# Conditioned transformer block: normalised-QK softmax attention, projection and tanh-GELU MLP

A Trainium2 kernel in raw Bass, and a series of changes to it. Each change is traced through the code, then its result is given.

The kernel runs four phases, `qkv_phase`, `attention_phase`, `proj_phase` and `mlp_phase`, which hand data on through the DRAM scratches `qkv_s`, `o_s` and `x1_s`. Inside each phase the engines run separate instruction streams in one `nc.Block`, ordered against each other by semaphores, most of whose counts grow with the block index. `iterate` peels the first and last trip of each loop, and two-slot buffers such as `h_hi[:, r]`, `w1_raw[:, slot]` and `x1[:, r]` let the preparation of block `i + 1` overlap the matmuls of block `i`. Most large matmuls split each operand into an F32R high part and a remainder and accumulate three products in PSUM. In the MLP, step `k` of 18 pairs one `fc1` group, one `gelu` call on ScalarE, one remainder on VectorE and one `fc2` accumulation, while SP streams the `w1` weights.

## The inputs

The reference program's inputs, by name, type and shape:

~~~text
x: float32 [2, 2048, 576]
cond_1152: float32 [2, 576]
L0_cond_g1: float32 [1]
L0_cond_g2: float32 [1]
L0_cond_qkv_w: float32 [1728, 576]
L0_cond_qkv_b: float32 [1728]
L0_cond_qg: float32 [1]
L0_cond_kg: float32 [1]
L0_cond_proj_w: float32 [576, 576]
L0_cond_proj_b: float32 [576]
L0_cond_fc1_w: float32 [2304, 576]
L0_cond_fc1_b: float32 [2304]
L0_cond_fc2_w: float32 [576, 2304]
L0_cond_fc2_b: float32 [576]
L0_cond_ada_w: float32 [3456, 576]
L0_cond_ada_b: float32 [3456]
~~~

## The kernel

This version passes the check below. Parts that the changes do not touch are left out, as marked.

~~~python
from contextlib import ExitStack
import concourse.bass as bass
import numpy as np
from concourse import mybir
F32 = mybir.dt.float32
F32R = mybir.dt.float32r
ACT = mybir.ActivationFunctionType
ALU = mybir.AluOpType
AX = mybir.AxisListType
P = 128
B, N, D = 2, 2048, 576
H, HD = 16, 36
F = 4 * D
KC = 5
KR = 116
DP = KC * KR
BLK = 512
NIT = N // BLK
TPB = BLK // P
NT = N // P
FC = F // P
PAIRS = H // 2
PW = 3 * 2 * HD
QK = 2 * 2 * HD
PKW = 3 * HD + 2
PKS = 112
VW = 64 + HD + 1
EPS = 1e-12
SHIFT_MSA, SCALE_MSA, GATE_MSA, SHIFT_MLP, SCALE_MLP, GATE_MLP = range(6)
def wait(eng, sem, value):
    if isinstance(value, int) and value <= 0:
        return
    eng.wait_ge(sem, value)
def iterate(eng, count, body):
    body(0, True, False)
    with eng.Fori(1, count - 1) as it:
        body(it, False, False)
    body(count - 1, False, True)
def f32(ap):
    return ap.bitcast(F32)
def build(nc, xT, cT, ada, adab, wqkv, qkvb, wp, pb, w1, f1b, w2, f2b, gains, outT):
    qkv_s = nc.dram_tensor("qkv_scratch", (B * NT, P, PAIRS * PW), F32, kind="Internal").ap()
    o_s = nc.dram_tensor("o_scratch", (B * NT, P, D), F32, kind="Internal").ap()
    x1_s = nc.dram_tensor("x1_scratch", (KR, KC, B * N), F32, kind="Internal").ap()
    with ExitStack() as ctx:
        ps = ctx.enter_context(nc.psum_tensor("ps", [P, 8, 512], F32))
        def sb(stack, name, shape, dt=F32):
            return stack.enter_context(nc.sbuf_tensor(name, shape, dt))
# ... lines 49 to 66 left out
def qkv_phase(nc, ctx, sb, ps, xT, cT, ada, adab, wqkv, qkvb, pb, f1b, f2b, gains, qkv_s,
              ident, ones, mod, gate_b, gain, qscale, bound, bound_hi, pb_t, f2b_t, f1b_t):
    PIECE = 2 * PW
    NP = PAIRS // 2
    with ExitStack() as st:
        def sem(name):
            return ctx.enter_context(nc.semaphore("a_" + name))
# ... lines 74 to 108 left out
        MODB, RB = ps[0:KR, 5, :], ps[0:KR, 4, :]
        with nc.Block() as block:
# ... lines 111 to 148 left out
            def _(pool):
                pool.memset(ident[:], 0.0).then_inc(setup, 1)
                pool.wait_ge(setup, 1)
                pool.affine_select(out=ident[:], in_=ident[:], compare_op=ALU.not_equal, fill=1.0, base=0,
                                   pattern=[[-1, P]], channel_multiplier=1).then_inc(ident_done, 1)
            def prep_act(act, i, r, part):
                if part == 0:
                    act.wait_ge(x_ld[r], 16 * (i // B + 1) if isinstance(i, int) else 8 * (i - r) + 16)
# ... lines 157 to 164 left out
                else:
# ... lines 166 to 172 left out
                    act.activation(h_hi[:, r], tmp[:], ACT.Copy).then_inc(hhi_done, 1)
            def prep_dve(dve, i, r, part):
                if part == 0:
                    dve.wait_ge(sq_done, 2 * (i + 1))
                    dve.tensor_tensor(h_lo[:, r], tmp[:], f32(h_hi[:, r]), ALU.subtract).then_inc(sqlo_done, 1)
                elif part == 1:
                    dve.wait_ge(nrm_done, i + 1)
                    dve.tensor_scalar(rb[0:KR], rb[0:KR], EPS, None, ALU.max).then_inc(r_max, 1)
                    dve.wait_ge(r_max, i + 1)
                    dve.reciprocal(rb[0:KR], rb[0:KR]).then_inc(r_rec, 1)
                    dve.wait_ge(r_rec, i + 1)
                    dve.tensor_scalar(rb[0:KR], rb[0:KR], float(D) ** 0.5, gain[0:KR, 0:1], ALU.mult,
                                      ALU.mult).then_inc(r_done, 1)
                    dve.wait_ge(r_done, i + 1)
                    dve.tensor_tensor(tmp[:], xb[:, r], rb[0:KR, :].unsqueeze(1).to_broadcast([KR, KC, BLK]),
                                      ALU.mult).then_inc(xr_done, 1)
                else:
                    dve.wait_ge(hhi_done, i + 1)
                    dve.tensor_tensor(h_lo[:, r], tmp[:], f32(h_hi[:, r]), ALU.subtract).then_inc(hlo_done, 1)
            @block.scalar
            def _(act):
                act.wait_ge(c_ld, 16)
                act.activation(c_e[:], c_t[:], ACT.Exp, scale=-1.0).then_inc(c_exp, 1)
                prep_act(act, 0, 0, 0)
                for q in range(NP):
                    act.wait_ge(w_ld, 16 * (q + 1))
                    act.activation(w_hi[:, :, q * PIECE:(q + 1) * PIECE], w_raw[:], ACT.Copy).then_inc(whi_done, 1)
                    if q == 0:
                        prep_act(act, 0, 0, 1)
                    if q == 1:
                        prep_act(act, 0, 0, 3)
                def tile(i, t):
                    tt = TPB * i + t
                    act.wait_ge(evac_done, 2 * tt + 2)
                    wait(act, red_done, tt)
                    act.activation(sqb[:], stage[:, t % 2, :, 0:QK], ACT.Square).then_inc(sqt_done, 1)
                    act.wait_ge(red_done, tt + 1)
                    act.activation(rt[:], ssb[:], ACT.Sqrt).then_inc(rt_done, 1)
                def body(it, first, last):
                    for r in range(B):
                        i = B * it + r
                        more = not (last and r == 1)
                        if more:
                            prep_act(act, i + 1, 1 - r, 0)
                        tile(i, 0)
                        tile(i, 1)
                        if more:
                            prep_act(act, i + 1, 1 - r, 1)
                            prep_act(act, i + 1, 1 - r, 2)
                        tile(i, 2)
                        tile(i, 3)
                iterate(act, NIT, body)
                act.wait_ge(mod_add, 2)
                for g in (GATE_MSA, GATE_MLP):
                    act.activation(mod[:, g], mod[:, g], ACT.Tanh).then_inc(tanh_done, 1)
            @block.vector
            def _(dve):
                dve.memset(ones32[:], 1.0).then_inc(ones_done, 1)
                dve.wait_ge(ones_done, 1)
                dve.tensor_copy(ones[:], ones32[:]).then_inc(ones_done, 1)
# ... lines 233 to 237 left out
                dve.tensor_tensor(c_s[:], c_t[:], c_e[:], ALU.mult).then_inc(c_silu, 1)
                prep_dve(dve, 0, 0, 0)
                dve.wait_ge(gain_ld, 64)
                dve.tensor_scalar(qscale[:], gain[:, 2:3], gain[:, 3:4], float(HD) ** 0.5, ALU.mult,
# ... lines 242 to 258 left out
                for q in range(NP):
# ... lines 260 to 262 left out
                    if q == 0:
                        prep_dve(dve, 0, 0, 1)
                        modulation(0, 2, 1)
                    if q == 1:
                        prep_dve(dve, 0, 0, 2)
                dve.wait_ge(bias_ld, 16)
                def scale(tt, t):
                    dve.wait_ge(rt_done, tt + 1)
                    dve.tensor_scalar(rt[:], rt[:], EPS, None, ALU.max).then_inc(t_max, 1)
                    dve.wait_ge(t_max, tt + 1)
                    dve.reciprocal(rt[:], rt[:]).then_inc(t_rec, 1)
                    dve.wait_ge(t_rec, tt + 1)
                    dve.tensor_scalar(rt[:, :, 0:2], rt[:, :, 0:2], qscale[:, 0:1], None, ALU.mult).then_inc(t_scl, 1)
                    dve.wait_ge(t_scl, tt + 1)
                    qk = stage[:, t % 2, :, 0:QK].rearrange("p a (h d) -> p a h d", d=HD)
                    dve.tensor_tensor(qk, qk, rt[:].unsqueeze(3).to_broadcast([P, PAIRS, 4, HD]),
                                      ALU.mult).then_inc(scale_done, 1)
                def tile(it, i, r, t, first):
                    tt = TPB * i + t
                    for h in range(2):
                        dve.wait_ge(qkv_mm, 2 * tt + h + 1)
                        if not (first and r == 0 and t < 2):
                            dve.wait_ge(st_dma[t % 2], 16 * (2 * i + t // 2))
                        dve.tensor_tensor(stage[:, t % 2, 4 * h:4 * h + 4].rearrange("p (n a) c -> p n (a c)", a=2),
                                          ps[:, 2 * h:2 * h + 2, 0:PIECE],
                                          bias[:, 2 * h * PIECE:(2 * h + 2) * PIECE].rearrange("p (n c) -> p n c", n=2),
                                          ALU.add).then_inc(evac_done, 1)
                    if not (first and r == 0 and t == 0):
                        scale(tt - 1, t + 1)
                    dve.wait_ge(sqt_done, tt + 1)
                    dve.tensor_reduce(ssb[:], sqb[:].rearrange("p a (h d) -> p a h d", d=HD), AX.X, ALU.add).then_inc(red_done, 1)
                def body(it, first, last):
                    for r in range(B):
                        i = B * it + r
                        more = not (last and r == 1)
                        for t in range(TPB):
                            tile(it, i, r, t, first)
                            if more and t < 3:
                                prep_dve(dve, i + 1, 1 - r, t)
                iterate(dve, NIT, body)
                scale(B * N // P - 1, 1)
                modulation(2, 6, 2)
                dve.wait_ge(late_ld, 48)
                dve.wait_ge(tanh_done, 2)
                for j, (g, b_t) in enumerate(((GATE_MSA, pb_t), (GATE_MLP, f2b_t))):
                    dve.tensor_tensor(gate_b[:, j], mod[:, g], b_t[:].unsqueeze(2).to_broadcast([KR, KC, B]),
                                      ALU.mult).then_inc(mod_done, 1)
            @block.tensor
            def _(pe):
                def modulate(s):
                    pe.wait_ge(aw_ld[s % 2], 16 * (s // 2 + 1))
                    for m in range(KC):
                        col = (s * KC + m) * B
                        for k in range(KC):
                            mm = pe.matmul(MODB[:, col:col + B], aw[:, s % 2, k, m * KR:(m + 1) * KR], c_s[:, k],
                                           start=k == 0, stop=k == KC - 1)
                    mm.then_inc(mod_mm, 1)
                def sum_squares(i, r):
                    pe.wait_ge(sqlo_done, i + 1)
                    wait(pe, nrm_done, i)
                    for k in range(KC):
                        for n, part in enumerate((h_hi, h_lo)):
                            mm = pe.matmul(RB, ones[0:KR, 0:KR], part[:, r, k], start=k == 0 and n == 0,
                                           stop=k == KC - 1 and n == 1)
                    mm.then_inc(ss_done, 1)
# ... lines 328 to 332 left out
                def tile(i, r, t, first):
                    tt = TPB * i + t
                    cols = slice(t * P, (t + 1) * P)
                    for h in range(2):
                        if first and r == 0 and t == 0:
                            pe.wait_ge(wlo_done, 2 * h + 2)
                        if not (first and r == 0 and t == 0):
                            pe.wait_ge(evac_done, 2 * tt + h - 1)
                        for k in range(KC):
                            for n, (a, w) in enumerate(((h_hi, w_hi), (h_hi, w_lo), (h_lo, w_hi))):
                                for q in (2 * h, 2 * h + 1):
                                    mm = pe.matmul(ps[:, q, 0:PIECE], a[:, r, k, cols], w[:, k, q * PIECE:(q + 1) * PIECE],
                                                   start=k == 0 and n == 0, stop=k == KC - 1 and n == 2)
                        mm.then_inc(qkv_mm, 1)
                def body(it, first, last):
                    for r in range(B):
                        i = B * it + r
                        pe.wait_ge(hlo_done, i + 1)
                        for t in range(TPB):
                            tile(i, r, t, first)
                            if t == 1 and not (last and r == 1):
                                sum_squares(i + 1, 1 - r)
                iterate(pe, NIT, body)
                for s in range(2, 6):
                    modulate(s)
def attention_phase(nc, ctx, sb, ps, qkv_s, o_s, w2, ident, bound, bound_hi, w2_hi, w2_lo):
    C = NIT
    with ExitStack() as st:
        def sem(name):
            return ctx.enter_context(nc.semaphore("b_" + name))
        pair = sb(st, "pair", [P, B, NT, PW])
        kT = sb(st, "kT", [PKW, B, 2, N], F32R)
        qT = sb(st, "qT", [PKW, 2, 2, BLK], F32R)
        vp = sb(st, "vp", [P, B, NT, VW])
        prob = sb(st, "prob", [P, 2, 2 * BLK])
        qpack = sb(st, "qpack", [P, TPB, 2, PKS], F32R)
        kpack = sb(st, "kpack", [P, TPB, 2, PKS], F32R)
        osb = sb(st, "osb", [VW, BLK])
        rl = sb(st, "rl", [P, TPB, 2])
        ofin = sb(st, "ofin", [P, 2, TPB, 2, HD])
        w2_raw = sb(st, "w2_raw", [P, 2, DP])
        cst = sb(st, "cst", [P, TPB, 2, 2])
        pair_ld = [sem(f"pair_ld{j}") for j in range(B)]
        w2_ld = [sem(f"w2_ld{j}") for j in range(2)]
        vzero, cst_done, rows_done = sem("vzero"), sem("cst_done"), sem("rows_done")
        q_hi, q_pack, k_hi, k_pack = sem("q_hi"), sem("q_pack"), sem("k_hi"), sem("k_pack")
        tp, qT_done, kT_done, v_done = sem("tp"), sem("qT_done"), sem("kT_done"), sem("v_done")
        s_mm, exp_done, pv_mm = sem("s_mm"), sem("exp_done"), sem("pv_mm")
        o_evac, ot_mm, rl_done, o_fin = sem("o_evac"), sem("ot_mm"), sem("rl_done"), sem("o_fin")
        o_dma = [sem(f"o_dma{j}") for j in range(2)]
        w2hi_done, w2lo_done = sem("w2hi_done"), sem("w2lo_done")
        TP, OT = ps[0:PKW, 6, :], ps[:, 7, :].rearrange("p (t c) -> p t c", t=TPB)
        NU = B * PAIRS * C
        with nc.Block() as block:
            @block.sync
            def _(sp):
                def load(it, r):
                    sp.dma_start(pair[:, r], qkv_s[r * NT:(r + 1) * NT, :, bass.ds(PW * it, PW)]
                                 .rearrange("t p c -> p t c")).then_inc(pair_ld[r], 16)
                def store(it, r, c):
                    u = C * (B * it + r) + c
                    sp.wait_ge(o_fin, u + 1)
                    sp.dma_start(o_s[r * NT + TPB * c:r * NT + TPB * (c + 1), :, bass.ds(2 * HD * it, 2 * HD)]
                                 .rearrange("t p c -> p t c"),
                                 ofin[:, c % 2].rearrange("p t h d -> p t (h d)")).then_inc(o_dma[c % 2], 16)
# ... lines 398 to 412 left out
            def _(pool):
                pool.memset(vp[:], 0.0).then_inc(vzero, 1)
                pool.wait_ge(vzero, 1)
                for r in range(B):
                    for h in range(2):
                        pool.memset(vp[:, r, :, 64 * h + HD:64 * h + HD + 1], 1.0).then_inc(vzero, 1)
                pool.wait_ge(vzero, 5)
                for k in range(2):
                    pool.dma_start(w2_raw[:, k], w2[:, k]).then_inc(w2_ld[k], 16)
                def take_v(it, r, first):
                    g = B * it + r
                    pool.wait_ge(pair_ld[r], 16 * (it + 1))
                    if not first:
                        pool.wait_ge(pv_mm, NT * C * (g - 1))
                    for h in range(2):
                        c = QK + h * HD
                        for half in (slice(0, NT // 2), slice(NT // 2, NT)):
                            pool.tensor_scalar(vp[:, r, half, 64 * h:64 * h + HD], pair[:, r, half, c:c + HD], 1.0, None,
                                               ALU.mult).then_inc(v_done, 1)
                take_v(0, 0, True)
# ... lines 433 to 440 left out
                        pool.dma_start(w2_raw[:, k % 2], w2[:, k + 2]).then_inc(w2_ld[k % 2], 16)
                for it in range(1, PAIRS):
                    for r in range(B):
                        take_v(it, r, False)
            @block.scalar
            def _(act):
                def body(it, first, last):
                    for r in range(B):
                        for c in range(C):
                            for kt in range(NT):
                                s = NT * (C * (B * it + r) + c) + kt
                                act.wait_ge(s_mm, s + 1)
                                if not (first and r == 0 and c == 0 and kt < 2):
                                    act.wait_ge(pv_mm, s - 1)
                                j = kt % 2
                                act.activation(prob[:, j], ps[:, 2 * j:2 * j + 2, :].rearrange("p a b -> p (a b)"),
                                               ACT.Exp).then_inc(exp_done, 1)
                iterate(act, PAIRS, body)
            @block.vector
            def _(dve):
                dve.memset(cst[:], 1.0).then_inc(cst_done, 1)
                dve.wait_ge(cst_done, 1)
                dve.tensor_copy(kpack[:, :, :, 3 * HD:PKW], cst[:]).then_inc(rows_done, 1)
                for j in range(2):
                    dve.tensor_scalar(qpack[:, :, :, 3 * HD + j:3 * HD + j + 1], cst[:, :, :, 0:1],
                                      f32(bound_hi[:, j:j + 1]), None, ALU.mult).then_inc(rows_done, 1)
                def pack_q(it, r, c):
                    n = C * (B * it + r) + c
                    dve.wait_ge(pair_ld[r], 16 * (it + 1))
                    src = pair[:, r, TPB * c:TPB * (c + 1), 0:2 * HD].rearrange("p t (h d) -> p t h d", d=HD)
                    dve.tensor_copy(qpack[:, :, :, 0:HD], src).then_inc(q_hi, 1)
                    dve.tensor_copy(qpack[:, :, :, HD:2 * HD], src)
                    dve.wait_ge(q_hi, n + 1)
                    dve.tensor_tensor(qpack[:, :, :, 2 * HD:3 * HD], src, f32(qpack[:, :, :, 0:HD]), ALU.subtract).then_inc(q_pack, 1)
# ... lines 475 to 482 left out
                def q_out(slot, h, group):
                    dve.wait_ge(tp, group + 1)
                    dve.tensor_copy(qT[:, slot, h], TP).then_inc(qT_done, 1)
                def k_out(r, h, c, group):
                    dve.wait_ge(tp, group + 1)
                    dve.tensor_copy(kT[:, r, h, BLK * c:BLK * (c + 1)], TP).then_inc(kT_done, 1)
                def take_o(u, slot, early):
                    dve.wait_ge(pv_mm, NT * (u + 1))
                    if not early:
                        dve.wait_ge(ot_mm, u)
                    dve.tensor_copy(osb[:], ps[0:VW, 4 + slot, :]).then_inc(o_evac, 1)
                def finish_o(u, slot, early):
                    dve.wait_ge(ot_mm, u + 1)
# ... lines 496 to 546 left out
            def _(pe):
                def turn(pack, h, t, mark):
                    mm = pe.transpose(TP[:, t * P:(t + 1) * P], f32(pack[:, t, h, 0:PKW]), ident[:])
                    if mark:
                        mm.then_inc(tp, 1)
                def scores(r, c, kt, u):
                    if kt == 0:
                        pe.wait_ge(qT_done, 2 * (u + 1))
                    if c == 0 and kt % TPB == 0:
                        pe.wait_ge(kT_done, 2 * u + 2 * (kt // TPB + 1))
                    j = kt % 2
                    for h in range(2):
# ... lines 559 to 570 left out
                for h in range(2):
# ... lines 572 to 575 left out
                    for t in range(TPB):
                        turn(qpack, h, t, t == TPB - 1)
                for kt in range(2):
                    scores(0, 0, kt, 0)
                def turn_o(u):
                    pe.wait_ge(o_evac, u + 1)
                    if not (isinstance(u, int) and u == 0):
                        pe.wait_ge(o_fin, u)
                    for t in range(TPB):
                        mm = pe.transpose(OT[:, t, 0:VW], osb[:, t * P:(t + 1) * P], ident[0:VW, 0:VW])
                    mm.then_inc(ot_mm, 1)
                def body(it, first, last):
                    for r in range(B):
                        final = last and r == 1
                        for c in range(C):
                            u = C * (B * it + r) + c
                            for kt in range(NT):
                                s = NT * u + kt
                                pe.wait_ge(exp_done, s + 1)
                                if kt + 2 < NT:
                                    scores(r, c, kt + 2, u)
                                elif c + 1 < C:
                                    scores(r, c + 1, kt + 2 - NT, u + 1)
                                elif not final:
                                    scores(1 - r, 0, kt + 2 - NT, u + 1)
                                group, t = divmod(kt, TPB)
                                if group < 2:
                                    if not (final and c == C - 1):
# ... lines 604 to 609 left out
                                elif not final:
# ... lines 611 to 614 left out
                                        else:
                                            pe.wait_ge(kT_done, 2 * C + 2 * u + 1)
                                    turn(kpack, group - 2, t, t == TPB - 1)
                                if kt == 3 and not (first and r == 0 and c == 0):
                                    turn_o(u - 1)
                                if kt == 0:
                                    if c == 0:
                                        pe.wait_ge(v_done, 4 * (B * it + r) + 4)
                                    if not (first and r == 0 and c < 2):
                                        pe.wait_ge(o_evac, u - 1)
                                O = ps[:, 4 + c % 2, :]
                                j = kt % 2
                                pe.matmul(O[0:64], vp[:, r, kt, 0:64], prob[:, j, 0:BLK], start=kt == 0, stop=kt == NT - 1)
                                pe.matmul(O[64:VW], vp[:, r, kt, 64:VW], prob[:, j, BLK:2 * BLK], start=kt == 0,
                                          stop=kt == NT - 1).then_inc(pv_mm, 1)
                iterate(pe, PAIRS, body)
                turn_o(NU - 1)
def proj_phase(nc, ctx, sb, ps, o_s, xT, wp, x1_s, ident, mod, gate_b):
    with ExitStack() as st:
        def sem(name):
            return ctx.enter_context(nc.semaphore("c_" + name))
        ob = sb(st, "ob", [P, B, TPB, DP])
        xb = sb(st, "cxb", [KR, B, KC, BLK])
        wp_raw = sb(st, "wp_raw", [KR, KC, DP])
        wp_hi = sb(st, "wp_hi", [KR, KC, DP], F32R)
        wp_lo = sb(st, "wp_lo", [KR, KC, DP], F32R)
# ... lines 641 to 650 left out
        NB = B * NIT
        with nc.Block() as block:
            @block.sync
            def _(sp):
                sp.dma_start(wp_raw[:], wp).then_inc(wp_ld, 16)
                sp.wait_ge(pad_done, 1)
                def load_o(it, r):
                    sp.dma_start(ob[:, r, :, 0:D], o_s[bass.ds(r * NT + TPB * it, TPB)]
                                 .rearrange("t p c -> p t c")).then_inc(o_ld[r], 16)
                def load_x(it, r):
                    sp.dma_start(xb[:, r], xT[:, :, bass.ds(r * N + BLK * it, BLK)]).then_inc(x_ld[r], 16)
# ... lines 662 to 679 left out
            def _(act):
                act.wait_ge(wp_ld, 16)
                act.activation(wp_hi[:], wp_raw[:], ACT.Copy).then_inc(whi_done, 1)
                def turn_hi(i, r, k):
                    act.wait_ge(tp, KC * i + k + 1)
                    act.activation(o_hi[:, r, k], ps[0:KR, (r + k) % 2, :], ACT.Copy).then_inc(hi_done, 1)
                for k in range(KC):
                    turn_hi(0, 0, k)
                def body(it, first, last):
                    for r in range(B):
                        i = B * it + r
                        for m in range(KC):
                            j = (KC * r + m) % 2
                            act.wait_ge(proj_mm, KC * i + m + 1)
                            if not (first and r == 0 and m < 2):
                                act.wait_ge(x1_done, KC * i + m - 1)
                            act.activation(gated[:, j], ps[0:KR, 2 + j, :], ACT.Identity, bias=gate_b[:, 0, m, r:r + 1],
                                           scale=mod[:, GATE_MSA, m, r:r + 1]).then_inc(gate_done, 1)
                            if not (last and r == 1):
# ... lines 699 to 701 left out
            def _(dve):
# ... lines 703 to 705 left out
                def turn_lo(i, r, k):
                    dve.wait_ge(hi_done, KC * i + k + 1)
                    dve.tensor_tensor(o_lo[:, r, k], ps[0:KR, (r + k) % 2, :], f32(o_hi[:, r, k]),
                                      ALU.subtract).then_inc(lo_done, 1)
                for k in range(KC):
# ... lines 711 to 724 left out
            def _(pe):
                def turn(it, i, r, k, early):
                    if k == 0:
                        pe.wait_ge(o_ld[r], 16 * (it + 1))
                    if not (early and k < 2):
                        pe.wait_ge(lo_done, KC * i + k - 1)
                    for t in range(TPB):
                        mm = pe.transpose(ps[0:KR, (r + k) % 2, t * P:(t + 1) * P],
                                          ob[:, r, t, k * KR:(k + 1) * KR], ident[:])
                    mm.then_inc(tp, 1)
# ... lines 735 to 737 left out
                def body(it, first, last):
                    for r in range(B):
                        i = B * it + r
                        pe.wait_ge(lo_done, KC * (i + 1))
                        for m in range(KC):
                            j = (KC * r + m) % 2
                            if not (first and r == 0 and m < 2):
                                pe.wait_ge(gate_done, KC * i + m - 1)
                            for k in range(KC):
                                for n, (w, a) in enumerate(((wp_hi, o_hi), (wp_lo, o_hi), (wp_hi, o_lo))):
                                    mm = pe.matmul(ps[0:KR, 2 + j, :], w[:, k, m * KR:(m + 1) * KR], a[:, r, k],
                                                   start=k == 0 and n == 0, stop=k == KC - 1 and n == 2)
                            mm.then_inc(proj_mm, 1)
                            if not (last and r == 1):
                                turn(it + r, i + 1, 1 - r, m, False)
                iterate(pe, NIT, body)
def mlp_phase(nc, ctx, sb, ps, x1_s, w1, outT, ones, mod, gate_b, gain, f1b_t, w2_hi, w2_lo):
    K_SQ, K_SS, K_REC, K_H = 3, 8, 9, 12
    with ExitStack() as st:
        def sem(name):
            return ctx.enter_context(nc.semaphore("d_" + name))
        x1 = sb(st, "x1", [KR, B, KC, BLK])
        tmp = sb(st, "dtmp", [KR, KC, BLK])
        rb = sb(st, "drb", [KR, BLK])
        h_hi = sb(st, "dh_hi", [KR, B, KC, BLK], F32R)
        h_lo = sb(st, "dh_lo", [KR, B, KC, BLK], F32R)
        w1_raw = sb(st, "w1_raw", [KR, 2, KC, P])
        w1_hi = sb(st, "w1_hi", [KR, 2, KC, P], F32R)
        w1_lo = sb(st, "w1_lo", [KR, 2, KC, P], F32R)
        act32 = sb(st, "act32", [P, 2, BLK])
# ... lines 768 to 779 left out
        NB = B * NIT
        RB = ps[0:KR, 7, :]
        with nc.Block() as block:
            @block.sync
            def _(sp):
                def load_w1(k, slot, count):
                    wait(sp, w1lo_done, count - 1)
                    wait(sp, w1hi_done, count - 1)
                    sp.dma_start(w1_raw[:, slot], w1[k]).then_inc(w1_ld[slot], 16)
                sp.dma_start(x1[:, 0], x1_s[:, :, 0:BLK]).then_inc(x_ld[0], 16)
                load_w1(0, 0, 0)
                load_w1(1, 1, 0)
                sp.dma_start(x1[:, 1], x1_s[:, :, N:N + BLK]).then_inc(x_ld[1], 16)
                def body(it, first, last):
                    for r in range(B):
                        i = B * it + r
                        for k in range(FC):
                            if not (last and r == 1 and k + 2 >= FC):
                                load_w1((k + 2) % FC, k % 2, FC * i + k + 2)
                            if k == 1 and not (first and r == 0) and not (last and r == 1):
                                sp.wait_ge(out_dma[1 - r], 16 * (it + r))
                                sp.dma_start(x1[:, 1 - r], x1_s[:, :, bass.ds((1 - r) * N + BLK * (it + r), BLK)]
                                             ).then_inc(x_ld[1 - r], 16)
                iterate(sp, NIT, body)
                for r in range(B):
                    sp.wait_ge(out_dma[r], 16 * NIT)
            def act_square(act, it, i, r, m):
                if m == 0:
                    act.wait_ge(x_ld[r], 16 * (it + 1))
                    wait(act, hlo_done, KC * i)
                    wait(act, fc1_mm, FC * (i - 1))
                act.activation(tmp[:, m], x1[:, r, m], ACT.Square).then_inc(sq_done, 1)
                act.activation(h_hi[:, r, m], x1[:, r, m], ACT.Square).then_inc(sqhi_done, 1)
            def act_norm(act, i):
                act.wait_ge(ss_done, i + 1)
                wait(act, xr_done, KC * i)
                act.activation(rb[:], RB, ACT.Sqrt).then_inc(nrm_done, 1)
            def act_h(act, i, r, m):
                act.wait_ge(xr_done, KC * i + m + 1)
                act.activation(tmp[:, m], tmp[:, m], ACT.Identity, bias=mod[:, SHIFT_MLP, m, r:r + 1],
                               scale=mod[:, SCALE_MLP, m, r:r + 1]).then_inc(aff_done, 1)
                act.wait_ge(aff_done, KC * i + m + 1)
                act.activation(h_hi[:, r, m], tmp[:, m], ACT.Copy).then_inc(hhi_done, 1)
            @block.scalar
            def _(act):
                def split_w1(slot, count, it, fours, k):
                    act.wait_ge(w1_ld[slot], 16 * fours)
                    wait(act, fc1_mm, count - 1)
                    act.activation(w1_hi[:, slot], w1_raw[:, slot], ACT.Copy).then_inc(w1hi_done, 1)
                for m in range(KC):
                    act_square(act, 0, 0, 0, m)
                split_w1(0, 0, 0, 1, 0)
                split_w1(1, 1, 0, 1, 1)
# ... lines 833 to 835 left out
                def gelu(i, k, early):
                    j, slot = FC * i + k, k % 2
                    act.wait_ge(fc1_mm, j + 1)
                    if not early:
                        act.wait_ge(alo_done, j - 1)
                    act.activation(act32[:, slot], ps[:, 5 + slot, :], ACT.Gelu_apprx_tanh, bias=f1b_t[:, k:k + 1])
                    if not early:
                        act.wait_ge(fc2_mm, j - 1)
                    act.activation(a_hi[:, slot], ps[:, 5 + slot, :], ACT.Gelu_apprx_tanh,
                                   bias=f1b_t[:, k:k + 1]).then_inc(gelu_done, 1)
                def gates(i, r, early):
                    act.wait_ge(fc2_mm, FC * (i + 1))
                    for m in range(KC):
                        n = KC * i + m
                        if not (early and m < 2):
                            act.wait_ge(out_done, n - 1)
                        act.activation(gated[:, (r + m) % 2], ps[0:KR, m, :], ACT.Identity,
                                       bias=gate_b[:, 1, m, r:r + 1], scale=mod[:, GATE_MLP, m, r:r + 1]).then_inc(gate_done, 1)
                def body(it, first, last):
                    for r in range(B):
                        i = B * it + r
                        more = not (last and r == 1)
                        for k in range(FC):
                            gelu(i, k, first and r == 0 and k < 2)
                            if k == 0 and not (first and r == 0):
                                gates(i - 1, 1 - r, first and r == 1)
                            if k == 1 and not (first and r == 0):
                                act.wait_ge(out_done, KC * i)
                                act.dma_start(outT[:, :, bass.ds((1 - r) * N + BLK * (it + r - 1), BLK)],
                                              x1[:, 1 - r]).then_inc(out_dma[1 - r], 16)
                            if more or k + 2 < FC:
                                j = FC * i + k + 2
                                split_w1(k % 2, j, it, FC // 2 * i + k // 2 + 2, k)
                            if more:
                                if K_SQ <= k < K_SQ + KC:
                                    act_square(act, it + r, i + 1, 1 - r, k - K_SQ)
                                if k == K_SS:
                                    act_norm(act, i + 1)
                                if K_H <= k < K_H + KC:
                                    act_h(act, i + 1, 1 - r, k - K_H)
                iterate(act, NIT, body)
                gates(NB - 1, 1, False)
                act.wait_ge(out_done, KC * NB)
                act.dma_start(outT[:, :, 2 * N - BLK:2 * N], x1[:, 1]).then_inc(out_dma[1], 16)
            @block.vector
            def _(dve):
                def square_lo(i, r, m):
                    dve.wait_ge(sqhi_done, KC * i + m + 1)
                    dve.tensor_tensor(h_lo[:, r, m], tmp[:, m], f32(h_hi[:, r, m]), ALU.subtract).then_inc(sqlo_done, 1)
                def reciprocal(i, part):
                    half = slice(part * BLK // 2, (part + 1) * BLK // 2)
                    if part == 0:
                        dve.wait_ge(nrm_done, i + 1)
                        dve.tensor_scalar(rb[:], rb[:], EPS, None, ALU.max).then_inc(r_max, 1)
                        dve.wait_ge(r_max, i + 1)
                    dve.reciprocal(rb[:, half], rb[:, half]).then_inc(r_rec, 1)
                    if part == 1:
                        dve.wait_ge(r_rec, 2 * i + 2)
                        dve.tensor_scalar(rb[:], rb[:], float(D) ** 0.5, gain[0:KR, 1:2], ALU.mult, ALU.mult).then_inc(r_done, 1)
                def normed(i, r, m):
                    if m == 0:
                        dve.wait_ge(r_done, i + 1)
                    dve.tensor_tensor(tmp[:, m], x1[:, r, m], rb[:], ALU.mult).then_inc(xr_done, 1)
                def h_low(i, r, m):
                    dve.wait_ge(hhi_done, KC * i + m + 1)
                    dve.tensor_tensor(h_lo[:, r, m], tmp[:, m], f32(h_hi[:, r, m]), ALU.subtract).then_inc(hlo_done, 1)
                def split_w1(slot, count):
                    dve.wait_ge(w1hi_done, count + 1)
                    dve.tensor_tensor(w1_lo[:, slot], w1_raw[:, slot], f32(w1_hi[:, slot]), ALU.subtract).then_inc(w1lo_done, 1)
                for m in range(KC):
                    square_lo(0, 0, m)
                split_w1(0, 0)
                split_w1(1, 1)
# ... lines 909 to 914 left out
                def add_x1(i, r):
                    for m in range(KC):
                        dve.wait_ge(gate_done, KC * i + m + 1)
                        dve.tensor_tensor(x1[:, r, m], x1[:, r, m], gated[:, (r + m) % 2], ALU.add).then_inc(out_done, 1)
                def body(it, first, last):
                    for r in range(B):
                        i = B * it + r
                        more = not (last and r == 1)
                        for k in range(FC):
                            j, slot = FC * i + k, k % 2
                            dve.wait_ge(gelu_done, j + 1)
                            dve.tensor_tensor(a_lo[:, slot], act32[:, slot], f32(a_hi[:, slot]), ALU.subtract).then_inc(alo_done, 1)
                            if k == 0 and not (first and r == 0):
                                add_x1(i - 1, 1 - r)
                            if more or k + 2 < FC:
                                split_w1(slot, j + 2)
                            if more:
                                if K_SQ <= k < K_SQ + KC:
                                    square_lo(i + 1, 1 - r, k - K_SQ)
                                if k in (K_REC, K_REC + 1):
                                    reciprocal(i + 1, k - K_REC)
                                if K_REC + 2 <= k < K_REC + 2 + KC:
                                    normed(i + 1, 1 - r, k - K_REC - 2)
                                if K_H <= k < K_H + KC:
                                    h_low(i + 1, 1 - r, k - K_H)
                iterate(dve, NIT, body)
                add_x1(NB - 1, 1)
            @block.tensor
            def _(pe):
                def sum_squares(i, r):
                    pe.wait_ge(sqlo_done, KC * (i + 1))
                    wait(pe, nrm_done, i)
                    for k in range(KC):
                        for n, part in enumerate((h_hi, h_lo)):
                            mm = pe.matmul(RB, ones[0:KR, 0:KR], part[:, r, k], start=k == 0 and n == 0,
                                           stop=k == KC - 1 and n == 1)
                    mm.then_inc(ss_done, 1)
                def fc1(i, r, k, early):
# ... lines 953 to 958 left out
                    for c in range(KC):
                        for n, (w, a) in enumerate(((w1_hi, h_hi), (w1_lo, h_hi), (w1_hi, h_lo))):
                            mm = pe.matmul(ps[:, 5 + slot, :], w[:, slot, c], a[:, r, c], start=c == 0 and n == 0,
                                           stop=c == KC - 1 and n == 2)
                    mm.then_inc(fc1_mm, 1)
                sum_squares(0, 0)
                fc1(0, 0, 0, True)
                def body(it, first, last):
                    for r in range(B):
                        i = B * it + r
                        more = not (last and r == 1)
                        for k in range(FC):
                            j, slot = FC * i + k, k % 2
                            if k + 1 < FC:
                                fc1(i, r, k + 1, first and r == 0 and k == 0)
                            elif more:
                                fc1(i + 1, 1 - r, 0, False)
                            if k == K_SS and more:
                                sum_squares(i + 1, 1 - r)
                            pe.wait_ge(alo_done, j + 1)
                            for m in range(KC):
                                if k == 0 and not (first and r == 0):
                                    pe.wait_ge(gate_done, KC * (i - 1) + m + 1)
                                for n, (w, a) in enumerate(((w2_hi, a_hi), (w2_lo, a_hi), (w2_hi, a_lo))):
                                    mm = pe.matmul(ps[0:KR, m, :], w[:, k, m * KR:(m + 1) * KR], a[:, slot],
                                                   start=k == 0 and n == 0, stop=k == FC - 1 and n == 2)
                            mm.then_inc(fc2_mm, 1)
                iterate(pe, NIT, body)
def rows(a, cols):
    out = np.zeros((DP, cols), np.float32)
    out[:D] = a
    return np.ascontiguousarray(out.reshape(KC, KR, cols).transpose(1, 0, 2))
def columns(a):
    out = np.zeros(a.shape[:-1] + (DP,), np.float32)
    out[..., :D] = a
    return out
def by_pair(a):
    return a.reshape((3, PAIRS, 2 * HD) + a.shape[1:]).swapaxes(0, 1).reshape(a.shape)
def kernel(x, cond_1152, L0_cond_g1, L0_cond_g2, L0_cond_qkv_w, L0_cond_qkv_b, L0_cond_qg, L0_cond_kg, L0_cond_proj_w,
# ... lines 998 to 1018 left out
    ap = {k: nc.dram_tensor(k, a.shape, F32, kind="ExternalInput").ap() for k, a in arrays.items()}
    outT = nc.dram_tensor("outT", (KR, KC, B * N), F32, kind="ExternalOutput").ap()
# ... lines 1021 to 1025 left out
~~~

## The check

Each version is built for the chip and then run in the instruction-level simulator with its race detector on. The run must end, and the outputs must be finite and agree with the reference within bounds. A version can fail by a data race (a PSUM bank conflict among them), a semaphore race, a deadlock, NaN or inf, wrong values, a read of memory that it has not written, or a refusal by the build. The simulator fills memory that was never written with NaN and refuses most reads of bytes that still belong to an earlier tile.

## Change 1, to the kernel above

~~~diff
--- before.py
+++ after.py
@@ -364,7 +364,7 @@
         kT = sb(st, "kT", [PKW, B, 2, N], F32R)
         qT = sb(st, "qT", [PKW, 2, 2, BLK], F32R)
         vp = sb(st, "vp", [P, B, NT, VW])
-        prob = sb(st, "prob", [P, 2, 2 * BLK])
+        prob = sb(st, "prob", [P, 4, 2 * BLK])
         qpack = sb(st, "qpack", [P, TPB, 2, PKS], F32R)
         kpack = sb(st, "kpack", [P, TPB, 2, PKS], F32R)
         osb = sb(st, "osb", [VW, BLK])
@@ -450,10 +450,10 @@
                             for kt in range(NT):
                                 s = NT * (C * (B * it + r) + c) + kt
                                 act.wait_ge(s_mm, s + 1)
-                                if not (first and r == 0 and c == 0 and kt < 2):
-                                    act.wait_ge(pv_mm, s - 1)
+                                if not (first and r == 0 and c == 0 and kt < 4):
+                                    act.wait_ge(pv_mm, s - 3)
                                 j = kt % 2
-                                act.activation(prob[:, j], ps[:, 2 * j:2 * j + 2, :].rearrange("p a b -> p (a b)"),
+                                act.activation(prob[:, kt % 4], ps[:, 2 * j:2 * j + 2, :].rearrange("p a b -> p (a b)"),
                                                ACT.Exp).then_inc(exp_done, 1)
                 iterate(act, PAIRS, body)
             @block.vector
@@ -624,8 +624,8 @@
                                         pe.wait_ge(o_evac, u - 1)
                                 O = ps[:, 4 + c % 2, :]
                                 j = kt % 2
-                                pe.matmul(O[0:64], vp[:, r, kt, 0:64], prob[:, j, 0:BLK], start=kt == 0, stop=kt == NT - 1)
-                                pe.matmul(O[64:VW], vp[:, r, kt, 64:VW], prob[:, j, BLK:2 * BLK], start=kt == 0,
+                                pe.matmul(O[0:64], vp[:, r, kt, 0:64], prob[:, kt % 4, 0:BLK], start=kt == 0, stop=kt == NT - 1)
+                                pe.matmul(O[64:VW], vp[:, r, kt, 64:VW], prob[:, kt % 4, BLK:2 * BLK], start=kt == 0,
                                           stop=kt == NT - 1).then_inc(pv_mm, 1)
                 iterate(pe, PAIRS, body)
                 turn_o(NU - 1)
~~~

The change gives `prob` four slots indexed by `kt % 4` and relaxes ScalarE's wait on `pv_mm` from `s - 1` to `s - 3`. Two things are to be checked: whether `pv_mm` at `s - 3` covers the last PE read of the slot that the `Exp` overwrites, and whether the larger `prob` fits in SBUF beside the phase's other buffers and `w2_hi` and `w2_lo`.

Since `NT` is 16, `kt % 4` equals `s % 4`, and the `Exp` of step `s` overwrites the slot filled at step `s - 4`. PE reads a slot with two matmuls, and the second increments `pv_mm`, so step `s - 4` brings it to `s - 3`. The Trainium skill's TensorE page says matmuls complete in program order, so this count covers the first matmul too. Steps 0 to 3 of the first body skip the wait, and their four slots have no earlier reader. The score banks still go by `kt % 2`, and PE waits for `exp_done` at `s + 1` before it calls `scores` for `kt + 2`. Every overwrite is ordered.

Per partition, `prob` grows from 8,192 to 16,384 bytes, and the buffers declared in `attention_phase` total 114,176. Printed uses of `w2_hi` and `w2_lo` span 18 × 580 fp32 words each, together 83,520 bytes. The sum is 197,696 bytes of the about 208 KiB that the skill's SBUF page calls usable. The remaining bytes, about 15,100, hold `ident` at 512 bytes, `mod` at 240 and the other small constants.

Verdict: it passes the check.

Result: the version passed the check.

## Change 2, to the kernel above

This one passes the check and is taken as given; some later changes start from it.

~~~diff
--- before.py
+++ after.py
@@ -929,8 +929,8 @@
                             if more or k + 2 < FC:
                                 split_w1(slot, j + 2)
                             if more:
-                                if K_SQ <= k < K_SQ + KC:
-                                    square_lo(i + 1, 1 - r, k - K_SQ)
+                                if 1 <= k < 1 + KC:
+                                    square_lo(i + 1, 1 - r, k - 1)
                                 if k in (K_REC, K_REC + 1):
                                     reciprocal(i + 1, k - K_REC)
                                 if K_REC + 2 <= k < K_REC + 2 + KC:
~~~

## Change 3, to the kernel above

~~~diff
--- before.py
+++ after.py
@@ -859,7 +859,7 @@
                             gelu(i, k, first and r == 0 and k < 2)
                             if k == 0 and not (first and r == 0):
                                 gates(i - 1, 1 - r, first and r == 1)
-                            if k == 1 and not (first and r == 0):
+                            if k == 2 and not (first and r == 0):
                                 act.wait_ge(out_done, KC * i)
                                 act.dma_start(outT[:, :, bass.ds((1 - r) * N + BLK * (it + r - 1), BLK)],
                                               x1[:, 1 - r]).then_inc(out_dma[1 - r], 16)
~~~

The change moves ScalarE's store of `x1[:, 1 - r]` to `outT` from step `k == 1` to step `k == 2`. Two things are to be checked: whether ScalarE reaches this store without any load that SP places after its `out_dma[1 - r]` wait, and whether the reload of `x1[:, 1 - r]` remains ordered after the store and before `act_square` reads it.

SP's step 1 issues `load_w1` with count `FC * i + 3` and then stops at `sp.wait_ge(out_dma[1 - r], 16 * (it + r))`. ScalarE's `split_w1` at steps 0 and 1 uses the loads of counts `FC * i + 2` and `FC * i + 3`, both ahead of that wait. In step 2 the store stands after `gelu` and before `split_w1`, whose count `FC * i + 4` is the first to need a load behind it. That `gelu` needs `alo_done` and `fc2_mm` at `FC * i + 1`, both from step 0, and its `fc1` group uses the weights of the load with count `FC * i + 2`. The store's `out_done` count, `KC * i`, comes from `add_x1` at VectorE step 0. ScalarE reaches the store.

In body `it`, row 0 (`r` = 1) has had `it + 1` stores and row 1 (`r` = 0) has had `it`. SP's `16 * (it + r)` therefore includes the moved store, and the reload follows it. The reload brings `x_ld[1 - r]` to `16 * (it + r + 1)`, the exact count `act_square` awaits at step `K_SQ` = 3, one step behind the store in ScalarE's stream. Both orders hold.

Verdict: it passes the check.

Result: the version passed the check.

## Change 4, on top of change 2

~~~diff
--- before.py
+++ after.py
@@ -752,7 +752,7 @@
                                 turn(it + r, i + 1, 1 - r, m, False)
                 iterate(pe, NIT, body)
 def mlp_phase(nc, ctx, sb, ps, x1_s, w1, outT, ones, mod, gate_b, gain, f1b_t, w2_hi, w2_lo):
-    K_SQ, K_SS, K_REC, K_H = 3, 8, 9, 12
+    K_SS, K_REC, K_H = 6, 7, 10
     with ExitStack() as st:
         def sem(name):
             return ctx.enter_context(nc.semaphore("d_" + name))
@@ -859,7 +859,7 @@
                             gelu(i, k, first and r == 0 and k < 2)
                             if k == 0 and not (first and r == 0):
                                 gates(i - 1, 1 - r, first and r == 1)
-                            if k == 1 and not (first and r == 0):
+                            if k == 2 and not (first and r == 0):
                                 act.wait_ge(out_done, KC * i)
                                 act.dma_start(outT[:, :, bass.ds((1 - r) * N + BLK * (it + r - 1), BLK)],
                                               x1[:, 1 - r]).then_inc(out_dma[1 - r], 16)
@@ -867,8 +867,8 @@
                                 j = FC * i + k + 2
                                 split_w1(k % 2, j, it, FC // 2 * i + k // 2 + 2, k)
                             if more:
-                                if K_SQ <= k < K_SQ + KC:
-                                    act_square(act, it + r, i + 1, 1 - r, k - K_SQ)
+                                if 1 <= k < 1 + KC:
+                                    act_square(act, it + r, i + 1, 1 - r, k - 1)
                                 if k == K_SS:
                                     act_norm(act, i + 1)
                                 if K_H <= k < K_H + KC:
~~~

The change starts `act_square` at step 1, lowers `K_SS`, `K_REC` and `K_H` by two, and moves ScalarE's `outT` store to step 2. Two things are to be checked: whether the `x_ld` count awaited in `act_square` is reachable without a later ScalarE instruction, through `out_dma` included, and whether the shifted `sum_squares`, `act_norm`, `reciprocal`, `normed` and `act_h` steps keep producers ahead of consumers.

Take block 1, where `it` is 0 and `r` is 1. ScalarE's step 1 calls `act_square(act, 1, 2, 0, 0)`, which waits for `x_ld[0]` at 32. The load before the loop gave 16, and the other 16 come from SP's reload of `x1[:, 0]`. Ahead of that reload SP waits for `out_dma[0]` at 16. The count is 0, because block 0's store is the first for that row, and ScalarE now issues it at `k == 2`, behind the `act_square` it is parked in. ScalarE waits for SP, and SP waits for ScalarE's later store.

The other engines stop behind this circle. VectorE's `square_lo(2, 0, 0)` needs `sqhi_done` at 11 and finds 10. The `a_lo` of step 2 is never issued, so `alo_done` stays at 20 while PE's step 2 needs 21. Block 0 gets through because its wait is for `x_ld[1]` at 16, which the load before the loop gives.

The shifted steps are consistent: `square_lo` ends at step 5, `sum_squares` and `act_norm` run at 6, `reciprocal` at 7 and 8, `normed` at `9 + m` and `act_h` at `10 + m`.

Verdict: it deadlocks.

Result: the version deadlocked.

~~~text
DeadlockException: Deadlock detected!
simulate(): machine quiescent with 47 timeline(s) still parked — deadlock:
  core 0 I-10599: parked on SemWait { wait: SyncWait { sync_type: semaphore, id: 191, ant_name: Some("d_x_ld0"), wait_mode: sem_ge_imm, wait_value: Some(32), wait_reg: None }, receive_overhead_ns: 4 }
  core 0 I-11906: parked on SemWait { wait: SyncWait { sync_type: semaphore, id: 198, ant_name: Some("d_sqhi_done"), wait_mode: sem_ge_imm, wait_value: Some(11), wait_reg: None }, receive_overhead_ns: 7 }
  core 0 I-11908: parked on DeviceAcquire { device: Engine { engine: DVE, component: WAIT_STAGE }, role: OTHER, parts: DeviceParts { mask: 65535, mode: 0 } }
  core 0 I-11910: parked on DeviceAcquire { device: Engine { engine: DVE, component: WAIT_STAGE }, role: OTHER, parts: DeviceParts { mask: 65535, mode: 0 } }
[cut]
~~~

## Change 5, on top of change 2

~~~diff
--- before.py
+++ after.py
@@ -796,7 +796,7 @@
                         for k in range(FC):
                             if not (last and r == 1 and k + 2 >= FC):
                                 load_w1((k + 2) % FC, k % 2, FC * i + k + 2)
-                            if k == 1 and not (first and r == 0) and not (last and r == 1):
+                            if k == 3 and not (first and r == 0) and not (last and r == 1):
                                 sp.wait_ge(out_dma[1 - r], 16 * (it + r))
                                 sp.dma_start(x1[:, 1 - r], x1_s[:, :, bass.ds((1 - r) * N + BLK * (it + r), BLK)]
                                              ).then_inc(x_ld[1 - r], 16)
@@ -867,8 +867,8 @@
                                 j = FC * i + k + 2
                                 split_w1(k % 2, j, it, FC // 2 * i + k // 2 + 2, k)
                             if more:
-                                if K_SQ <= k < K_SQ + KC:
-                                    act_square(act, it + r, i + 1, 1 - r, k - K_SQ)
+                                if 1 <= k < 1 + KC:
+                                    act_square(act, it + r, i + 1, 1 - r, k - 1)
                                 if k == K_SS:
                                     act_norm(act, i + 1)
                                 if K_H <= k < K_H + KC:
~~~

The change starts ScalarE's `act_square` at step 1 and moves SP's reload of `x1[:, 1 - r]` from step 1 to step 3. Two things are to be checked: whether the `w1hi_done` and `w1lo_done` counts SP awaits before that reload are reachable while `act_square` waits on `x_ld`, and whether earlier reads of `tmp` and `h_hi[:, 1 - r]` are complete before `act_square` overwrites them.

Before the reload at step 3, SP runs `load_w1` with counts up to `FC * i + 5`, so it needs `w1hi_done` and `w1lo_done` at `FC * i + 4`. In ScalarE's step 1, `gelu`, the `outT` store and `split_w1` with count `FC * i + 3` all precede `act_square`, so `w1hi_done` reaches `FC * i + 4` before ScalarE parks on `x_ld`. VectorE's step 1 waits for that `gelu` and that split, and issues its own `split_w1` ahead of `square_lo`, bringing `w1lo_done` to `FC * i + 4`. The store, released by `add_x1` at VectorE step 0, satisfies `out_dma[1 - r]`. SP therefore reaches the reload while ScalarE waits.

The earlier VectorE reader of `tmp` is `h_low` of block `i`. `act_square` at `m == 0` waits for `hlo_done` at `KC * (i + 1)`, five increments for each block through `i`. PE's last reads of `h_hi[:, 1 - r]` are the `fc1` groups of block `i - 1`, and the wait for `fc1_mm` at `FC * i` counts all 18 of them. Both waits move with the call, so the earlier step overwrites nothing still in use.

Verdict: it passes the check.

Result: the version passed the check.
